# A change to a kernel

A Trainium2 kernel in Tile for eight cores. Each change is traced through the code before it is run; then its result is given, and at the end why.

## The inputs

From the reference program:

~~~python
kernel_name = 'mk_prb_d1_jaxref_r4_10e0ce'
~~~

The reference program's inputs, by name, type and shape, before any split over the cores:

~~~text
L0_attn_x: bfloat16 [2, 2048, 256]
L0_attn_W_in: bfloat16 [256, 1024]
L0_attn_conv_w: bfloat16 [512, 4]
L0_attn_conv_b: bfloat16 [512]
L0_attn_W_x: bfloat16 [512, 96]
L0_attn_W_dt: bfloat16 [64, 512]
L0_attn_b_dt: bfloat16 [512]
L0_attn_A_log: bfloat16 [512, 16]
L0_attn_D: bfloat16 [512]
L0_attn_W_out: bfloat16 [512, 256]
L0_ffn_ln1_g: bfloat16 [256]
L0_ffn_ln1_b: bfloat16 [256]
L0_ffn_ln2_g: bfloat16 [256]
L0_ffn_ln2_b: bfloat16 [256]
L0_ffn_wq: bfloat16 [256, 256]
L0_ffn_bq: bfloat16 [256]
L0_ffn_wk: bfloat16 [256, 256]
L0_ffn_bk: bfloat16 [256]
L0_ffn_wv: bfloat16 [256, 256]
L0_ffn_bv: bfloat16 [256]
L0_ffn_wo: bfloat16 [256, 256]
L0_ffn_bo: bfloat16 [256]
L0_ffn_gate_w: bfloat16 [256, 8]
L0_ffn_gate_b: bfloat16 [8]
L0_ffn_w1: bfloat16 [8, 256, 1024]
L0_ffn_b1: bfloat16 [8, 1024]
L0_ffn_w2: bfloat16 [8, 1024, 256]
L0_ffn_b2: bfloat16 [8, 256]
~~~

## The kernel

This version passes the check below. Parts that the changes do not touch are left out, as marked.

~~~python
from contextlib import ExitStack
import concourse.bass as bass
from concourse import mybir
from concourse.kernels.custom_comms import collective
from concourse.kernels.custom_comms.operand import DstId, remote_transfer
from concourse.kernels.custom_comms.subchip_allgather import NODE, plan
from concourse.libnrt import PhysicalAddress
ACT = mybir.ActivationFunctionType
ALU = mybir.AluOpType
AX = mybir.AxisListType
BF = mybir.dt.bfloat16
F32 = mybir.dt.float32
I32 = mybir.dt.int32
I16 = mybir.dt.int16
U32 = mybir.dt.uint32
EPS = 1e-5
ALPHA2 = 3.75 * 3.75
QUADS = [[0, 1, 2, 3], [4, 5, 6, 7]]
NBLK = 11
def input_shard_spec():
    return {
        "L0_attn_x": ("core_a", None, None),
        "L0_attn_W_dt": (None, ("core_b", "hbm")),
        "L0_attn_b_dt": (("core_b", "hbm"),),
        "L0_attn_A_log": (("core_b", "hbm"), None),
        "L0_attn_D": (("core_b", "hbm"),),
    }
def kernel(tc, ins, outs):
    nc = tc.nc
    P = {k.replace("L0_attn_", "a_").replace("L0_ffn_", "f_"): v for k, v in ins.items()}
    V, S, G, T, SY = nc.vector, nc.scalar, nc.gpsimd, nc.tensor, nc.sync
    with ExitStack() as es:
        p0 = es.enter_context(tc.tile_pool(name="p0", bufs=1))
        att = es.enter_context(tc.tile_pool(name="att", bufs=1))
        ps = es.enter_context(tc.tile_pool(name="ps", bufs=1, space=bass.MemoryType.PSUM))
        mb = es.enter_context(tc.tile_pool(name="mb", bufs=1))
        st_es = ExitStack()
        st = st_es.enter_context(tc.tile_pool(name="st", bufs=1))
        def SP(nm):
            return ps.tile([128, 2, 512], F32, name=nm, tag="S", bufs=2)
        def MP(shape, dt=F32, nm="m"):
            return ps.tile(shape, dt, name=nm, tag="m", bufs=1)
        def YP(shape, dt=F32, nm="y"):
            return ps.tile(shape, dt, name=nm, tag="y", bufs=2)
        def quad_exchange(out, src_of):
            same = plan(4, 0) == plan(4, 1)
            with tc.collective(replica_groups=[list(range(8))], shared_outs=[out], sems=2) as tcc:
                passed = tcc.remote_sem_update_broadcast(tcc.sems[1]).ins
                for arm in tc.SwitchCoreId([mybir.EngineType.Pool], n=NODE if same else 4 * NODE):
                    me = plan(4, arm.node_id_4 & 1)[arm.pa.phys]
                    transfers = []
                    for d, w in enumerate(me.writes):
                        pa = PhysicalAddress.from_phys(w.dst)
                        transfers.append(remote_transfer(dst_ids=[DstId(rid=pa.rid, pnc=pa.pnc)], dma_engine_mask=w.engines,
                                                         remote_sem=tcc.sems[0].sem, src=src_of(d), dst=out[:, me.rank, :]))
                    tcc.remote_dma_fused(transfers)
                tcc.wait_inc(tcc.sems[0], 16, acquire=[out])
                tcc.wait_inc(tcc.sems[1], passed.remote_sem_inc(), acquire=[out])
        ET = mybir.EngineType
# ... lines 60 to 62 left out
        def wload(nm, src, pool, eng, n):
            t = pool.tile([128, 2, n], BF, name=nm)
            eng.dma_start(out=t[:], in_=src.rearrange("(k p) f -> p k f", p=128))
            return t
        def vecload(nm, src, n, eng, pool=p0):
            tb = pool.tile([128, n], BF, name=nm + "b")
            eng.dma_start(out=tb[:], in_=src[:].rearrange("(k p) -> p k", p=128))
            tf = pool.tile([128, n], F32, name=nm)
            return tb, tf
        wq = wload("wq", P["f_wq"][:, :], st, S, 256)
        wk = wload("wk", P["f_wk"][:, :], st, S, 256)
        c4 = SY.partition_id() % 4
        xo = p0.tile([128, 4, 256], BF, name="xo")
        SY.dma_start(out=xo[:], in_=x[0, bass.ds(c4 * 512, 512), :].rearrange("(t p) f -> p t f", p=128))
        xh = st.tile([3, 256], BF, name="xh")
        SY.dma_start(out=xh[:], in_=x[0, bass.ds((c4 * 512 + 2045) % 2048, 3), :])
        win = wload("win", P["a_W_in"][:, :], st, SY, 1024)
        cwb = st.tile([128, 2048], BF, name="cwb")
        SY.dma_start(out=cwb[:], in_=P["a_conv_w"][:, :].rearrange("c j -> (c j)").unsqueeze(0).to_broadcast([128, 2048]))
        g1b, g1 = vecload("g1", P["f_ln1_g"], 2, S)
        b1b, b1v = vecload("b1v", P["f_ln1_b"], 2, S)
        bq_pad = p0.tile([128, 4], BF, name="bq_pad")
# ... lines 85 to 88 left out
        wx = st.tile([128, 4, 96], BF, name="wx")
        S.dma_start(out=wx[:], in_=P["a_W_x"][:, :].rearrange("(k p) f -> p k f", p=128))
        wv = wload("wv", P["f_wv"][:, :], st, SY, 256)
        bv_bc = p0.tile([128, 256], BF, name="bv_bc")
        SY.dma_start(out=bv_bc[:], in_=P["f_bv"][:].unsqueeze(0).to_broadcast([128, 256]))
        wdt = st.tile([64, 128], BF, name="wdt")
        SY.dma_start(out=wdt[:], in_=P["a_W_dt"][:, :])
        Dv_b, Dv = vecload("Dv", P["a_D"], 1, SY)
        bdt_b, bdt = vecload("bdt", P["a_b_dt"], 1, SY)
        alog_b = p0.tile([128, 16], BF, name="alog_b")
        SY.dma_start(out=alog_b[:], in_=P["a_A_log"][:, :])
        bo_bc = p0.tile([128, 256], BF, name="bo_bc")
        SY.dma_start(out=bo_bc[:], in_=P["f_bo"][:].unsqueeze(0).to_broadcast([128, 256]))
        wout = p0.tile([128, 4, 256], BF, name="wout")
        wo_pad = p0.tile([128, 4, 256], BF, name="wo_pad")
        gb_bc = p0.tile([128, 8], BF, name="gb_bc")
        gwb = p0.tile([128, 2, 8], BF, name="gwb")
        b1e = p0.tile([128, 1024], BF, name="b1e")
        b2e = p0.tile([128, 256], BF, name="b2e")
        ident = p0.tile([128, 128], BF, name="ident")
        identf = p0.tile([128, 128], F32, name="identf")
        onesf = p0.tile([128, 128], F32, name="onesf")
        onesb = p0.tile([128, 128], BF, name="onesb")
        V.memset(onesb[:], 1.0)
        V.memset(onesf[:], 1.0)
        G.affine_select(out=ident[:], in_=onesb[:], compare_op=ALU.is_equal, fill=0.0, base=0, pattern=[[-1, 128]], channel_multiplier=1)
        epst = p0.tile([128, 1], F32, name="epst")
        V.memset(epst[:], EPS)
        tiny = p0.tile([128, 1], F32, name="tiny")
        V.memset(tiny[:], 1e-6)
        jk = p0.tile([128, 1], F32, name="jk")
        S.activation(jk[:], epst[:], ACT.Sqrt)
        av0 = ps.tile([128, 2, 256], F32, name="av0")
        V.memset(av0[:], 0.0)
        wqp = st.tile([128, 2, 4, 128], BF, name="wqp")
        wkp = st.tile([128, 2, 4, 128], BF, name="wkp")
        V.memset(wqp[:], 0.0)
        V.memset(wkp[:], 0.0)
        hm = st.tile([3, 4], F32, name="hm")
        hmo = st.tile([3, 1], F32, name="hmo")
        aux1 = p0.tile([128, 1], F32, name="aux1")
        bmask = st.tile([128, 128], BF, name="bmask")
        self4 = p0.tile([128, 4], F32, name="self4")
        bsum4 = p0.tile([128, 4], BF, name="bsum4")
        xnh = st.tile([128, 256], BF, name="xnh")
# ... lines 134 to 143 left out
        pg4 = G.partition_id() % 4
        G.tensor_copy(hmo[:], hm[:, bass.ds(pg4, 1)])
        wu = ps.tile([128, 2, 128], F32, name="wu", tag="y", bufs=2)
        for i in range(60):
            T.matmul(wu[:, i % 2, :], lhsT=ident[:], rhs=ident[:], start=True, stop=True)
        stt = st.tile([128, 21, 6], F32, name="stt")
        mv = p0.tile([128, 21, 2], F32, name="mv")
        sq2 = st.tile([128, 2, 5], F32, name="sq2")
        rr = p0.tile([128, 2, 5], F32, name="rr")
        nn = p0.tile([128, 2, 5], F32, name="nn")
        G.memset(mv[:, 20, :], 1.0)
        def ln_stats(t, src):
            V.bn_stats(out=stt[:, t, :], in_=src)
            V.bn_aggr(out=mv[:, t, :], in_=stt[:, t, :])
        eps2 = p0.tile([128, 1], F32, name="eps2")
        V.memset(eps2[:], EPS * EPS)
        def rstd(sl):
            S.activation(sq2[:, 0, :], mv[:, sl, 1], ACT.Sqrt, bias=epst[:])
            S.activation(sq2[:, 1, :], mv[:, sl, 1], ACT.Sqrt, bias=eps2[:], scale=1.0 + EPS)
            V.reciprocal(rr[:], sq2[:])
            V.scalar_tensor_tensor(nn[:], mv[:, sl, 0].unsqueeze(1).to_broadcast([128, 2, 5]), -1.0, rr[:], ALU.mult, ALU.mult)
        OWN = slice(16, 21)
# ... lines 166 to 171 left out
        V.bn_stats(out=stt[0:3, 20, :], in_=xh[:])
        for t in range(4):
            V.bn_aggr(out=mv[:, 16 + t, :], in_=stt[:, 16 + t, :])
        V.bn_aggr(out=mv[0:3, 20, :], in_=stt[0:3, 20, :])
# ... lines 176 to 178 left out
        wkg = st.tile([128, 2, 512], BF, name="wkg")
        for k in range(2):
            V.tensor_scalar(wkg[:, k, :], wkp[:, k].rearrange("p g c -> p (g c)"), g1[:, k:k + 1], None, ALU.mult)
        wc = [st.tile([128, 2, 512], BF, name=f"wc{j}") for j in range(4)]
        def wcmul(j, eng):
            cwj = cwb[:].rearrange("p (c j) -> p j c", j=4)[:, j, :]
            eng.tensor_tensor(wc[j][:], win[:, :, 0:512], cwj.unsqueeze(1).to_broadcast([128, 2, 512]), ALU.mult)
        qbias = p0.tile([128, 4], F32, name="qbias")
# ... lines 187 to 193 left out
        mblk = st.tile([128, 4, 128], BF, name="mblk")
        def bank_bf(tile):
            return tile[:].rearrange("p a b -> p (a b)").bitcast(BF)[:, 0:1024].rearrange("p (k n) -> p k n", k=2)
        hnTo = st.tile([128, 2, 512], BF, name="hnTo")
        xnTo = st.tile([128, 2, 515], BF, name="xnTo")
        tp = bank_bf(SP("tp"))
        hn = st.tile([128, 4, 256], BF, name="hn")
# ... lines 201 to 207 left out
        kbias = p0.tile([128, 4], F32, name="kbias")
# ... lines 209 to 214 left out
        xn = st.tile([128, 4, 256], BF, name="xn")
# ... lines 216 to 222 left out
        kv0m = st.tile([128, 1600], BF, name="kv0m")
        k13m = st.tile([128, 1536], BF, name="k13m")
        kv0 = att.tile([128, 4, 1600], BF, name="kv0")
        k13 = att.tile([128, 4, 1536], BF, name="k13")
        vm = kv0m[:, 512:1600].rearrange("p (t h c) -> p t h c", t=4, h=16)
        G.memset(vm[:, :, :, 0:1], 1.0)
        def qk_mm(w, g, tile):
            for k in range(2):
                T.matmul(tile, lhsT=w[:, k, g, :], rhs=hnTo[:, k, :], start=(k == 0), stop=(k == 1))
# ... lines 232 to 241 left out
        def kslice(g, kt):
            if g == 0:
                return kv0[:, kt // 4, 128 * (kt % 4):128 * (kt % 4) + 128]
            return k13[:, kt // 4, 512 * (g - 1) + 128 * (kt % 4):512 * (g - 1) + 128 * (kt % 4) + 128]
        def vslice(h, kt):
            c = 512 + 272 * (kt % 4) + 17 * h
            return kv0[:, kt // 4, c:c + 17]
        cvh = st.tile([128, 4], F32, name="cvh")
        V.tensor_copy(cvb[:], cvb_b[:])
        V.tensor_scalar(cvh[:], cvb[:], 0.5, None, ALU.mult)
        wxh = st.tile([128, 4, 96], BF, name="wxh")
        V.tensor_scalar(wxh[:], wx[:], 0.5, None, ALU.mult)
        qT0 = st.tile([128, 4, 512], BF, name="qT0")
        qT = [att.tile([128, 512], BF, name=f"qTa{g}") for g in range(4)]
        tq = st.tile([128, 4, 512], BF, name="tq")
        xso = st.tile([128, 4, 512], BF, name="xso")
        reso = st.tile([128, 4, 512], BF, name="reso")
        G.tensor_copy(identf[:], ident[:])
        cp2 = {}
        def conv_own_tokens(c):
            cp2[c] = YP([128, 512], nm="cps")
            cps = cp2[c][:]
            i = 0
            for j in (2, 3, 0, 1):
                for k in range(2):
                    T.matmul(cps, lhsT=wc[j][:, k, 128 * c:128 * c + 128], rhs=xnTo[:, k, j:j + 512], start=(i == 0), stop=(i == 7))
                    i += 1
        def silu_own_tokens(c):
            cps = cp2[c][:]
            t_ = st.tile([128, 512], BF, name="sit", bufs=2)
            S.activation(t_[:], cps, ACT.Tanh, scale=0.5, bias=cvh[:, c:c + 1])
            V.tensor_scalar(t_[:], t_[:], 1.0, None, ALU.add)
            V.scalar_tensor_tensor(xso[:, c, :], cps, cvb[:, c:c + 1], t_[:], ALU.add, ALU.mult)
        def res_own_tokens(c):
            rp_ = YP([128, 512], nm="rps")
            for k in range(2):
                T.matmul(rp_[:], lhsT=win[:, k, 512 + 128 * c:640 + 128 * c], rhs=xnTo[:, k, 3:515], start=(k == 0), stop=(k == 1))
            yield
            t_ = st.tile([128, 512], BF, name="sit", bufs=2)
            S.activation(t_[:], rp_[:], ACT.Tanh, scale=0.5)
            yield
            V.tensor_scalar(t_[:], t_[:], 1.0, None, ALU.add)
            V.tensor_tensor(reso[:, c, :], rp_[:], t_[:], ALU.mult)
        def qvar(g):
            qm = YP([128, 512], nm="qm")
            T.matmul(qm[:], lhsT=mblk[:, g, :], rhs=qT0[:, g, :], start=True, stop=True)
            V.tensor_tensor(tq[:, g, :], qm[:], qT0[:, g, :], ALU.mult)
        def place_aux(sqt, g, tile_of):
            npad = st.tile([128, 4, 4, 32], BF, name="npad", tag="npad", bufs=4) if tile_of is None else tile_of
            G.memset(npad[:], 0.0)
            V.tensor_scalar(npad[:, :, :, 0], sqt[:, :, 4 * g:4 * g + 4], -1.0, None, ALU.mult)
            pp = MP([128, 512], nm="pp")
            for t in range(4):
                T.matmul(pp[:, 128 * t:128 * t + 128], lhsT=npad[:, t].rearrange("p j c -> p (j c)"), rhs=ident[:], start=True, stop=True)
            V.tensor_tensor(qT[g][:], pp[:], qT0[:, g, :], ALU.add)
        xd_d = nc.dram_tensor("xd_d", [96, 512], BF)
        xg_d = nc.dram_tensor("xg_d", [4, 96, 512], BF)
        oT = att.tile([128, 4, 512], BF, name="oT")
        rlall = p0.tile([128, 4, 16], F32, name="rlall")
        pend = []
        qbd = [att.tile([128, 4, 256], BF, name=f"qbd{i}") for i in range(2)]
        for t_ in qbd:
            G.memset(t_[:], 0.0)
        def spread(s, g):
            for j in range(4):
                V.tensor_copy(qbd[g % 2][32 * j:32 * j + 32, j, :], qT[g][32 * j:32 * j + 32, 256 * s:256 * s + 256])
        def unit_s(s, g, kp):
            out = []
            for pr in range(2):
                sp = SP("sps")
                for i in range(2):
                    T.matmul(sp[:, i, :], lhsT=kslice(g, 2 * kp + i), rhs=qbd[g % 2][:, 2 * pr:2 * pr + 2, :].rearrange("p a t -> p (a t)"), start=True, stop=True)
                pe = att.tile([128, 2, 512], BF, name="pe", bufs=4)
                S.activation(pe[:], sp[:], ACT.Exp)
                out.append(pe)
            pend.append((s, g, kp, out))
            if kp == 2 and (s, g) != (1, 3):
                spread(*((s, g + 1) if g < 3 else (1, 0)))
        def unit_av():
            s, g, kp, pt = pend.pop(0)
            av = av0[:, g % 2, :]
            for i in range(2):
                for j in range(4):
                    T.matmul(av[32 * j:32 * j + 17, :], lhsT=vslice(4 * g + j, 2 * kp + i), rhs=pt[j // 2][:, i, 256 * (j % 2):256 * (j % 2) + 256], start=(kp == 0 and i == 0), stop=(kp == 7 and i == 1))
            if kp == 7:
                norms.append(norm_steps(s, g, av))
        norms = []
        def norm_steps(s, g, av):
# ... lines 330 to 332 left out
            oraw = att.tile([128, 256], F32, name="oraw", bufs=1)
# ... lines 334 to 341 left out
            rpad = att.tile([128, 2, 4, 32], F32, name="rpad", bufs=1)
# ... lines 343 to 350 left out
        g2b, g2 = vecload("g2", P["f_ln2_g"], 2, SY)
        b2b, b2v = vecload("b2v", P["f_ln2_b"], 2, SY)
        xnb = p0.tile([128, 4, 256], F32, name="xnb")
        utri = p0.tile([128, 128], BF, name="utri")
        nhalf = p0.tile([128, 2], F32, name="nhalf")
        gw2 = p0.tile([128, 2, 8], F32, name="gw2")
        gconst = p0.tile([128, 8], F32, name="gconst")
        iota8 = p0.tile([128, 8], F32, name="iota8")
        iotan = p0.tile([128, 512], I16, name="iotan")
        iotab = p0.tile([128, NBLK], F32, name="iotab")
        iotap = p0.tile([128, NBLK], F32, name="iotap")
        ohz = p0.tile([128, 4, 128], BF, name="ohz")
        def own_residual():
            for t in range(4):
                V.tensor_scalar(xnb[:, t, :], xo[:, t, :], mv[:, 16 + t, 0:1], rr[:, 0, t:t + 1], ALU.subtract, ALU.mult)
            G.tensor_tensor(xnb[:], xnb[:], bo_bc[:].unsqueeze(1).to_broadcast([128, 4, 256]), ALU.add)
        def late_constants():
# ... lines 368 to 383 left out
            gwf = st.tile([128, 2, 8], F32, name="gwf")
            b2bc = st.tile([128, 2, 128], F32, name="b2bc")
# ... lines 386 to 426 left out
        sq = st.tile([128, 4, 16], F32, name="sq")
# ... lines 428 to 449 left out
        unit_av()
        xdp = MP([96, 512])
        for c in range(4):
            T.matmul(xdp[:], lhsT=wxh[:, c, :], rhs=xso[:, c, :], start=(c == 0), stop=(c == 3))
        xd = st.tile([96, 512], BF, name="xd")
        V.tensor_copy(xd[:], xdp[:])
        SY.dma_start(out=xd_d[:, :], in_=xd[:])
        xs = p0.tile([128, 4, 512], BF, name="xs")
        sres = p0.tile([128, 4, 512], BF, name="sres")
        collective(tc, "AllGather", ALU.bypass, QUADS, [xd_d[:, :]], [xg_d[:, :, :]])
        quad_exchange(xs[:], lambda d: xso[:, d, :])
        for d_, s_ in ((Dv, Dv_b), (bdt, bdt_b)):
            V.tensor_copy(d_[:], s_[:])
        Dvh = p0.tile([128, 1], F32, name="Dvh")
        V.tensor_scalar(Dvh[:], Dv[:], 0.5, None, ALU.mult)
        An = p0.tile([128, 16], F32, name="An")
        S.activation(An[:], alog_b[:], ACT.Exp)
        V.tensor_scalar(An[:], An[:], -1.0, None, ALU.mult)
        for _ in late_constants():
            pass
        m1.close()
        dt = p0.tile([128, 2048], F32, name="dt")
        dtx = p0.tile([128, 2048], BF, name="dtx")
        def dt_front():
            dtr = st.tile([64, 4, 512], BF, name="dtr")
            SY.dma_start(out=dtr[:], in_=xg_d[:, 0:64, :].rearrange("r p t -> p r t"))
            for q in range(4):
                dps = YP([128, 512], nm="dps")
                T.matmul(dps[:], lhsT=wdt[:], rhs=dtr[:, q, :], start=True, stop=True)
                if q % 2:
                    yield
                    S.activation(dt[:, 512 * q - 512:512 * q], dprev[:], ACT.Softplus, bias=bdt[:])
                    S.activation(dt[:, 512 * q:512 * q + 512], dps[:], ACT.Softplus, bias=bdt[:])
                dprev = dps
        def dtx_half(cp):
            V.scalar_tensor_tensor(dtx[:, 1024 * cp:1024 * cp + 1024], dt[:, 1024 * cp:1024 * cp + 1024], 0.5, xs[:, 2 * cp:2 * cp + 2, :].rearrange("p a t -> p (a t)"), ALU.mult, ALU.mult)
        carry = p0.tile([128, 16], F32, name="carry")
        ypt = {}
        MB = {}
        def m_l(c, n):
            bct = [mb.tile([128, 1024], BF, name=f"bc{b}", bufs=(2, 3)[b]) for b in range(2)]
            MB[(c, n)] = bct
            for b in range(2):
                SY.dma_start(out=bct[b][:].rearrange("p (r t) -> p r t", r=2), in_=xg_d[2 * c:2 * c + 2, 64 + 16 * b + n, :].unsqueeze(0).to_broadcast([128, 2, 512]))
        def m_a(c, n):
            sl = slice(1024 * c, 1024 * c + 1024)
            bct = MB[(c, n)]
            dA = mb.tile([128, 1024], F32, name="dA", bufs=2)
            S.activation(dA[:], dt[:, sl], ACT.Exp, scale=An[:, n:n + 1])
            dB = mb.tile([128, 1024], BF, name="dB", bufs=2)
            G.tensor_tensor(dB[:], dtx[:, sl], bct[0][:], ALU.mult)
            MB[(c, n)] = (bct, dA, dB)
        def m_b(c, n):
            bct, dA, dB = MB[(c, n)]
            hh = mb.tile([128, 1024], BF, name="hh", bufs=2)
            V.tensor_tensor_scan(hh[:], dA[:], dB[:], 0.0 if c == 0 else carry[:, n:n + 1], ALU.mult, ALU.add)
            if c < 1:
                G.tensor_copy(carry[:, n:n + 1], hh[:, 1023:1024])
            hc = mb.tile([128, 1024], BF, name="hc", bufs=3)
            (G if n % 4 == 3 else V).tensor_tensor(hc[:], hh[:], bct[1][:], ALU.mult)
            MB[(c, n)] = hc
        def m_c(c, n):
            if n == 0:
                ypt[c] = [YP([128, 512], nm="yps") for _ in range(2)]
            hc = MB.pop((c, n))
            for h in range(2):
                T.matmul(ypt[c][h][:], lhsT=ident[:], rhs=hc[:, 512 * h:512 * h + 512], start=(n == 0), stop=(n == 15))
            if n == 15:
                for h in range(2):
                    q = 2 * c + h
                    yt = mb.tile([128, 512], BF, name="yt", tag="yt", bufs=1)
                    V.scalar_tensor_tensor(yt[:], xs[:, q, :], Dvh[:], ypt[c][h][:], ALU.mult, ALU.add)
                    V.scalar_tensor_tensor(sres[:, q, :], yt[:], 0.5, sres[:, q, :], ALU.mult, ALU.mult)
        ACC = [xnb[:, 2 * s:2 * s + 2, :] for s in range(2)]
        D = {}
        def TP(s, shape, dt=F32, nm="tpm"):
            if s == 0:
                return MP(shape, dt, nm=nm)
            return ps.tile(shape, dt, name=nm, tag="S", bufs=2)
        def warm(s, n):
            if s == 1:
                for _ in range(n):
                    T.matmul(av0[:, 0, :], lhsT=ident[:], rhs=oT[:, 0, 0:256], start=True, stop=True)
        def pre(s):
            x1 = mm.tile([128, 2, 256], F32, name="x1", bufs=1)
            z = mm.tile([128, 2, 256], F32, name="z", bufs=1)
            zT = mm.tile([128, 2, 256], F32, name="zT", bufs=1)
            sto = mm.tile([128, 2, 6], F32, name="sto")
            mvo = mm.tile([128, 2, 2], F32, name="mvo")
            op = TP(s, [128, 2, 256], nm="op")
            for t in range(2):
                for g in range(4):
                    T.matmul(op[:, t, :], lhsT=oT[:, g, 256 * s + 128 * t:256 * s + 128 * t + 128], rhs=wo_pad[:, g, :], start=(g == 0), stop=(g == 3))
            yield 1
            V.tensor_tensor(x1[:], op[:], xnb[:, 2 * s:2 * s + 2, :], ALU.add)
            for t in range(2):
                V.bn_stats(out=sto[:, t, :], in_=x1[:, t, :])
                V.bn_aggr(out=mvo[:, t, :], in_=sto[:, t, :])
            warm(s, 16)
            r2 = mm.tile([128, 2], F32, name="r2")
            V.tensor_scalar(r2[:], mvo[:, :, 1], EPS, None, ALU.add)
            G.tensor_tensor(r2[:], r2[:], nhalf[:], ALU.pow)
            for _ in range(4):
                yield
            for t in range(2):
                V.tensor_scalar(z[:, t, :], x1[:, t, :], mvo[:, t, 0:1], r2[:, t:t + 1], ALU.subtract, ALU.mult)
                G.tensor_copy(zb[:, 2 * s + t, :], z[:, t, :])
            for _ in range(3):
                yield
            ztp = TP(s, [128, 2, 256], nm="ztp")
            for t in range(2):
                for k in range(2):
                    T.transpose(ztp[:, k, 128 * t:128 * t + 128], z[:, t, 128 * k:128 * k + 128], identf[:])
            warm(s, 4)
            yield 1
            V.tensor_copy(zT[:], ztp[:])
            xr = ACC[s]
            G.tensor_tensor(xr, x1[:], xo[:, 2 * s:2 * s + 2, :], ALU.add)
            for _ in range(3):
                yield
            lgp = TP(s, [128, 2, 8], nm="lgp")
            for t in range(2):
                for k in range(2):
                    T.matmul(lgp[:, t, :], lhsT=zT[:, k, 128 * t:128 * t + 128], rhs=gw2[:, k, :], start=(k == 0), stop=(k == 1))
            warm(s, 8)
            yield 1
            lg = mm.tile([128, 2, 8], F32, name="lg")
            V.tensor_tensor(lg[:], lgp[:], gconst[:].unsqueeze(1).to_broadcast([128, 2, 8]), ALU.add)
            mx8 = mm.tile([128, 2, 8], F32, name="mx8")
            ix8 = mm.tile([128, 2, 8], U32, name="ix8")
            for t in range(2):
                V.max(out=mx8[:, t, :], in_=lg[:, t, :])
                V.max_index(out=ix8[:, t, :], in_max=mx8[:, t, :], in_values=lg[:, t, :])
            idxf = mm.tile([128, 2], F32, name="idxf")
            V.tensor_copy(idxf[:], ix8[:, :, 0])
            oh = ohz[:, 2 * s:2 * s + 2, 0:8]
            V.tensor_tensor(oh, iota8[:].unsqueeze(1).to_broadcast([128, 2, 8]), idxf[:].unsqueeze(2).to_broadcast([128, 2, 8]), ALU.is_equal)
            yield
        def route():
            rkp = TP(1, [128, 5, 8], nm="rkp")
            for t in range(4):
                for u in range(t):
                    T.matmul(rkp[:, t, :], lhsT=onesb[:], rhs=ohz[:, u, 0:8], start=(u == 0), stop=False)
                T.matmul(rkp[:, t, :], lhsT=utri[:], rhs=ohz[:, t, 0:8], start=(t == 0), stop=True)
            for u in range(4):
                T.matmul(rkp[:, 4, :], lhsT=onesb[:], rhs=ohz[:, u, 0:8], start=(u == 0), stop=(u == 3))
            warm(1, 20)
            rk = mm.tile([128, 5, 8], F32, name="rk")
            V.tensor_copy(rk[:], rkp[:])
            ni = mm.tile([128, 8], I32, name="ni")
            V.tensor_scalar(ni[:], rk[:, 4, :], 127.0, None, ALU.add)
            V.tensor_single_scalar(ni[:], ni[:], 7, ALU.arith_shift_right)
            nb = mm.tile([128, 8], F32, name="nb")
            V.tensor_copy(nb[:], ni[:])
            ex = mm.tile([128, 8], F32, name="ex")
            V.tensor_tensor_scan(ex[:], onesf[:, 0:8], nb[:], 0.0, ALU.mult, ALU.add)
            V.tensor_tensor(ex[:], ex[:], nb[:], ALU.subtract)
            pa = mm.tile([128, 4, 8], F32, name="pa")
            V.scalar_tensor_tensor(pa[:], ex[:].unsqueeze(1).to_broadcast([128, 4, 8]), 128.0, rk[:, 0:4, :], ALU.mult, ALU.add)
            V.tensor_tensor(pa[:], pa[:], ohz[:, :, 0:8], ALU.mult)
            pos = mm.tile([128, 3, 4], F32, name="pos")
            V.tensor_reduce(pos[:, 0, :], pa[:], AX.X, ALU.add)
            for c in range(1, 3):
                V.tensor_scalar(pos[:, c, :], pos[:, 0, :], -512.0 * c, None, ALU.add)
            cmp = mm.tile([128, NBLK, 8], F32, name="cmp")
            V.tensor_tensor(cmp[:], iotab[:].unsqueeze(2).to_broadcast([128, NBLK, 8]), ex[:].unsqueeze(1).to_broadcast([128, NBLK, 8]), ALU.is_ge)
            eb = mm.tile([128, NBLK], F32, name="eb")
            V.tensor_reduce(eb[:], cmp[:], AX.X, ALU.add)
            V.tensor_scalar(eb[:], eb[:], -1.0, None, ALU.add)
            ebi = mm.tile([128, NBLK], I32, name="ebi")
            V.tensor_copy(ebi[:], eb[:])
            eoh = mm.tile([128, NBLK], BF, name="eoh")
            V.tensor_scalar(eoh[:], eb[:], iotap[:, 0:1], None, ALU.is_equal)
            _, ereg = nc.values_load_multi_w_load_instructions(ebi[0:1, 0:NBLK], engines=[ET.PE], min_val=0, max_val=7)
            bp = MP([128, 8, NBLK], nm="bp")
            for f in range(8):
                T.matmul(bp[:, f, :], lhsT=b1e[:, 128 * f:128 * f + 128], rhs=eoh[:], start=True, stop=True)
            blkb = mm.tile([128, 8, NBLK], F32, name="blkb")
            V.tensor_copy(blkb[:], bp[:])
            XT = mm.tile([128, 2, 128 * NBLK], BF, name="XT")
            for c in range(3):
                w = min(512, 128 * NBLK - 512 * c)
                pds = [att.tile([128, 2, 512], BF, name="pd", tag="pe", bufs=4) for _ in range(2)]
                for t in range(4):
                    V.tensor_scalar(pds[t // 2][:, t % 2, 0:w], iotan[:, 0:w], pos[:, c, t:t + 1], None, ALU.is_equal)
                xp = SP("xp")
                for k in range(2):
                    for t in range(4):
                        T.matmul(xp[:, k, 0:w], lhsT=zb[:, t, 128 * k:128 * k + 128], rhs=pds[t // 2][:, t % 2, 0:w], start=(t == 0), stop=(t == 3))
                for k in range(2):
                    S.activation(XT[:, k, 512 * c:512 * c + w], xp[:, k, 0:w], ACT.Identity, scale=g2[:, k:k + 1], bias=b2v[:, k:k + 1])
            D[0] = (ereg, blkb, XT, pos)
        def places():
            ereg, blkb, XT, pos = D[0]
            dg = mm.tile([128, 4, 128], F32, name="dg", tag="zT", bufs=1)
            for t in range(4):
                G.tensor_scalar(dg[:, t, :], identf[:], pos[:, 0, t:t + 1], 1.0, ALU.mult, ALU.mult)
            pbp = YP([128, 512], nm="pbp")
            ohp = YP([128, 512], nm="ohp")
            for t in range(4):
                T.matmul(pbp[:, 128 * t:128 * t + 128], lhsT=onesf[:], rhs=dg[:, t, :], start=True, stop=True)
                T.matmul(ohp[:, 128 * t:128 * t + 128], lhsT=ohz[:, t, :], rhs=ident[:], start=True, stop=True)
            posb = mm.tile([128, 512], F32, name="posb", tag="z", bufs=1)
            S.activation(posb[:], pbp[:], ACT.Copy)
            S.activation(OUT["ohT"][:], ohp[:], ACT.Copy)
            D[1] = posb
        def place_rows(q):
            V.tensor_scalar(OUT["PT"][q], D[1][:], iotap[:, q:q + 1], None, ALU.is_equal)
        def moe():
            ereg, blkb, XT, pos = D[0]
            ysb = OUT["ysb"]
            def up(b):
                mp = SP("mp")
                for f in range(8):
                    for k in range(2):
                        T.matmul(mp[:, f // 4, 128 * (f % 4):128 * (f % 4) + 128], lhsT=w1[:, bass.ds(ereg[b], 1), k, 128 * f:128 * f + 128].rearrange("p a f -> p (a f)"), rhs=XT[:, k, 128 * b:128 * b + 128], start=(k == 0), stop=(k == 1))
                mid = mb.tile([128, 8, 128], BF, name="mid", tag="hh", bufs=2)
                V.tensor_tensor(mid[:], mp[:].rearrange("p h (f c) -> p (h f) c", f=4), blkb[:, :, b].unsqueeze(2).to_broadcast([128, 8, 128]), ALU.add)
                S.activation(mid[:], mid[:], ACT.Relu)
                return mid
            def down(b, mid):
                yp = YP([128, 256], nm="ypy")
                for f in range(8):
                    T.matmul(yp[:], lhsT=mid[:, f, :], rhs=w2[:, bass.ds(ereg[b], 1), f, :].rearrange("p a f -> p (a f)"), start=(f == 0), stop=(f == 7))
                V.tensor_copy(ysb[:, b, :], yp[:])
            prev = None
            for b in range(NBLK + 1):
                cur = up(b) if b < NBLK else None
                if b == 0:
                    places()
                if prev is not None:
                    down(b - 1, prev)
                    place_rows(b - 1)
                prev = cur
        def finish(t):
            ohT, ysb, PT = OUT["ohT"], OUT["ysb"], OUT["PT"]
            tsl = slice(128 * t, 128 * t + 128)
            fp = TP(1, [128, 256], nm="fp")
            for c in range(4):
                T.matmul(fp[:], lhsT=yo[:, c, tsl], rhs=wout[:, c, :], start=(c == 0), stop=False)
            T.matmul(fp[:], lhsT=ohT[:, tsl], rhs=b2e[:], start=False, stop=False)
            for q in range(NBLK):
                T.matmul(fp[:], lhsT=PT[q][:, tsl], rhs=ysb[:, q, :], start=False, stop=(q == NBLK - 1))
            oo = mm.tile([128, 256], BF, name="oo", bufs=2)
            V.tensor_tensor(oo[:], fp[:], ACC[t // 2][:, t % 2, :], ALU.add)
            ev = evs[t]
            with tc.collective(replica_groups=[list(range(8))], shared_outs=[ev], sems=1) as cc:
                (recv,) = cc.sems
                cc.remote_dma_broadcast_einops(ev, oo[:], remote_sem=recv, repeat="R p f -> S p R f")
                cc.wait_inc(recv, 16, acquire=[ev])
            SY.dma_start(out=outs[0][:, :, :].rearrange("b (c t p) f -> t p (b c) f", c=4, t=4)[t], in_=ev)
        def redo_with_max():
            own_residual()
            for g in range(4):
                for j in range(4):
                    V.memset(qT[g][32 * j:32 * j + 1, :], 0.0)
            for g in range(4):
                mx = mm.tile([128, 4, 4], F32, name="mx", bufs=2)
                for sl in range(2):
                    spread(sl, g)
                    for j in range(4):
                        for t in range(2):
                            mr = mm.tile([128, 4], F32, name="mr", bufs=2)
                            for r in range(4):
                                sp = MP([128, 512], nm="mxp")
                                T.matmul(sp[:], lhsT=qbd[g % 2][:, j, 128 * t:128 * t + 128], rhs=kv0[:, r, 0:512] if g == 0 else k13[:, r, 512 * g - 512:512 * g], start=True, stop=True)
                                V.tensor_reduce(mr[:, r:r + 1], sp[:], AX.X, ALU.max)
                            V.tensor_reduce(mx[:, 2 * sl + t, j:j + 1], mr[:], AX.X, ALU.max)
                npad = att.tile([128, 4, 4, 32], BF, name="npadm", tag="pe", bufs=4)
                G.memset(npad[:], 0.0)
                V.tensor_scalar(npad[:, :, :, 0], mx[:], -1.0, None, ALU.mult)
                pp = MP([128, 512], nm="ppm")
                for t in range(4):
                    T.matmul(pp[:, 128 * t:128 * t + 128], lhsT=npad[:, t].rearrange("p j c -> p (j c)"), rhs=ident[:], start=True, stop=True)
                V.tensor_tensor(qT[g][:], pp[:], qT[g][:], ALU.add)
            spread(0, 0)
            for u in range(64):
                unit_s(*units[u])
                unit_av()
                if norms:
                    for _ in norms.pop(0):
                        pass
        def front():
            for q in range(4):
                yield from res_own_tokens(q)
            quad_exchange(sres[:], lambda d: reso[:, d, :])
            yield
            yield from dt_front()
            dtx_half(0)
            yield
            dtx_half(1)
            yield
            ready.append(1)
        ready = []
        mu = [(c, n) for c in range(2) for n in range(16)]
        mi = [0]
        def mstep():
            i = mi[0]
            if i < 32:
                m_l(*mu[i])
            if 1 <= i < 33:
                m_a(*mu[i - 1])
            if 2 <= i < 34:
                m_b(*mu[i - 2])
            if 4 <= i < 36:
                m_c(*mu[i - 4])
            mi[0] += 1
        fr = front()
        tail = None
        m0 = None
        s0 = None
        started = []
        held = {"n": None, "s": None}
        END = object()
        wl = None
        def pump():
            nonlocal s0
            did = False
            if norms and not held["s"]:
                did = True
                held["n"] = next(norms[0], END)
                if held["n"] is END:
                    norms.pop(0)
                    held["n"] = None
            if s0 is not None and not held["n"]:
                did = True
                held["s"] = next(s0, END)
                if held["s"] is END:
                    s0, held["s"] = None, None
            return did
        m2 = ExitStack()
        m2.enter_context(tc.manual_schedule(engines={ET.DVE, ET.Activation, ET.PE}))
        for u in range(4, 64):
# ... lines 783 to 786 left out
            for _ in range(2):
                if fr is not None and next(fr, END) is END:
                    fr = None
                    st_es.close()
                    wp = es.enter_context(tc.tile_pool(name="wp", bufs=1))
                    mm = es.enter_context(tc.tile_pool(name="mm", bufs=1))
                    w1 = wp.tile([128, 8, 2, 1024], BF, name="w1")
                    w2 = wp.tile([128, 8, 8, 256], BF, name="w2")
                    wl = list(range(8))
                    zb = mm.tile([128, 4, 256], BF, name="zb")
            if wl and u % 2 and u > 16:
                e = wl.pop(0)
                SY.dma_start(out=w1[:, e], in_=P["f_w1"][e].rearrange("(k p) f -> p k f", p=128))
                SY.dma_start(out=w2[:, e], in_=P["f_w2"][e].rearrange("(k p) f -> p k f", p=128))
            if ready and m0 is None:
                m0 = u
            if m0 is not None and mi[0] < 36 * (u - m0 + 1) / (65 - m0):
                mstep()
            if u >= 34 and not norms and not started:
                started.append(1)
                s0 = pre(0)
            unit_av()
            pump()
        unit_av()
        m2.close()
        while pump():
            pass
        while mi[0] < 36:
            mstep()
        yo = dt[:, 0:1024].bitcast(BF).rearrange("p (c t) -> p c t", c=4)
        quad_exchange(yo, lambda d: sres[:, d, :])
        OUT = {"ohT": mm.tile([128, 512], BF, name="ohT"), "ysb": mm.tile([128, NBLK, 256], BF, name="ysb")}
        pt4 = [mb.tile([128, 4, 512], BF, name="PTa", tag="dA", bufs=2) for _ in range(2)]
        pt2 = [mb.tile([128, 2, 512], BF, name="PTb", tag="hc", bufs=3) for _ in range(2)]
        OUT["PT"] = [pt4[q // 4][:, q % 4, :] for q in range(8)] + [pt2[(q - 8) // 2][:, q % 2, :] for q in range(8, NBLK)]
        for _ in pre(1):
            pass
        rng = mm.tile([128, 64], F32, name="rng")
        rlf = rlall[:].rearrange("p t h -> p (t h)")
        V.tensor_scalar(rng[:], rlf, 2.0 ** -80, None, ALU.is_ge)
        V.scalar_tensor_tensor(rng[:], rlf, 2.0 ** 80, rng[:], ALU.is_le, ALU.mult)
        cnt = mm.tile([128, 1], F32, name="cnt")
        V.tensor_reduce(cnt[:], rng[:], AX.X, ALU.add)
        cntp = MP([128, 1], nm="cntp")
        T.matmul(cntp[:], lhsT=onesf[:], rhs=cnt[:], start=True, stop=True)
        bad = mm.tile([128, 1], I32, name="bad")
        V.tensor_scalar(bad[:], cntp[:], 128.0 * 64 - 0.5, None, ALU.is_lt)
        route()
        moe()
        badr = nc.values_load(bad[0:1, 0:1], min_val=0, max_val=1)
        with tc.If(badr > 0):
            redo_with_max()
            for sl in range(2):
                for _ in pre(sl):
                    pass
            route()
            moe()
        evs = [xs[:].rearrange("p a t -> p (a t)").rearrange("p (r f) -> p r f", r=8), dtx[:].rearrange("p (r f) -> p r f", r=8),
               dt[:, 1024:2048].bitcast(BF).rearrange("p (r f) -> p r f", r=8), sres[:].rearrange("p a t -> p (a t)").rearrange("p (r f) -> p r f", r=8)]
        for t in range(4):
            finish(t)
~~~

## The check

Each version is built for the chip and then run in the instruction-level simulator with its race detector on. The run must end, and the outputs must be finite and agree with the reference within bounds. A version can fail by a data race, a semaphore race, a deadlock, NaN or inf, wrong values, a read of memory that it has not written, or a refusal by the build. The simulator fills memory that was never written with NaN and refuses most reads of bytes that still belong to an earlier tile. Tile gives a tile its slot at its first write; tiles of one tag take their slots in the order in which the code first writes them, while other ready work may be reordered; a deadlock over slots is found when the kernel is built. The race detector takes semaphore waits and drains, with what follows from them, as order. Queue order serves between TensorE's matmuls and transposes, except in the row-tile case below; on another engine it does not order a compute instruction's write after an earlier compute instruction's read, whatever the distance. It also counts as data races, when nothing orders them, two engines on one PSUM bank and 32-partition quadrant, reads included; two matmuls from different row tiles of one tiling mode into one bank and quadrant; and two Pool instructions in which different Q7 cores both read or both write the same 16 partitions, the cores being counted from each operand's start partition. A wait on an engine's compute instruction covers its earlier compute instructions. Most reads of SBUF or PSUM bytes last written under another tensor's name are refused, padding included.

## Change 1, to the kernel above

~~~diff
--- before.py
+++ after.py
@@ -16,6 +16,7 @@
 EPS = 1e-5
 ALPHA2 = 3.75 * 3.75
 QUADS = [[0, 1, 2, 3], [4, 5, 6, 7]]
+NFIX = 9
 NBLK = 11
 def input_shard_spec():
     return {
@@ -585,6 +586,7 @@
             oh = ohz[:, 2 * s:2 * s + 2, 0:8]
             V.tensor_tensor(oh, iota8[:].unsqueeze(1).to_broadcast([128, 2, 8]), idxf[:].unsqueeze(2).to_broadcast([128, 2, 8]), ALU.is_equal)
             yield
+        CH = ((0, 512), (512, 512), (1024, 128), (1152, 256))
         def route():
             rkp = TP(1, [128, 5, 8], nm="rkp")
             for t in range(4):
@@ -604,13 +606,6 @@
             ex = mm.tile([128, 8], F32, name="ex")
             V.tensor_tensor_scan(ex[:], onesf[:, 0:8], nb[:], 0.0, ALU.mult, ALU.add)
             V.tensor_tensor(ex[:], ex[:], nb[:], ALU.subtract)
-            pa = mm.tile([128, 4, 8], F32, name="pa")
-            V.scalar_tensor_tensor(pa[:], ex[:].unsqueeze(1).to_broadcast([128, 4, 8]), 128.0, rk[:, 0:4, :], ALU.mult, ALU.add)
-            V.tensor_tensor(pa[:], pa[:], ohz[:, :, 0:8], ALU.mult)
-            pos = mm.tile([128, 3, 4], F32, name="pos")
-            V.tensor_reduce(pos[:, 0, :], pa[:], AX.X, ALU.add)
-            for c in range(1, 3):
-                V.tensor_scalar(pos[:, c, :], pos[:, 0, :], -512.0 * c, None, ALU.add)
             cmp = mm.tile([128, NBLK, 8], F32, name="cmp")
             V.tensor_tensor(cmp[:], iotab[:].unsqueeze(2).to_broadcast([128, NBLK, 8]), ex[:].unsqueeze(1).to_broadcast([128, NBLK, 8]), ALU.is_ge)
             eb = mm.tile([128, NBLK], F32, name="eb")
@@ -621,48 +616,95 @@
             eoh = mm.tile([128, NBLK], BF, name="eoh")
             V.tensor_scalar(eoh[:], eb[:], iotap[:, 0:1], None, ALU.is_equal)
             _, ereg = nc.values_load_multi_w_load_instructions(ebi[0:1, 0:NBLK], engines=[ET.PE], min_val=0, max_val=7)
+            pa = mm.tile([128, 4, 8], F32, name="pa")
+            V.scalar_tensor_tensor(pa[:], ex[:].unsqueeze(1).to_broadcast([128, 4, 8]), 128.0, rk[:, 0:4, :], ALU.mult, ALU.add)
+            V.tensor_tensor(pa[:], pa[:], ohz[:, :, 0:8], ALU.mult)
+            pos = mm.tile([128, 4, 4], F32, name="pos")
+            V.tensor_reduce(pos[:, 0, :], pa[:], AX.X, ALU.add)
+            for c in range(1, 4):
+                V.tensor_scalar(pos[:, c, :], pos[:, 0, :], -float(CH[c][0]), None, ALU.add)
             bp = MP([128, 8, NBLK], nm="bp")
             for f in range(8):
                 T.matmul(bp[:, f, :], lhsT=b1e[:, 128 * f:128 * f + 128], rhs=eoh[:], start=True, stop=True)
             blkb = mm.tile([128, 8, NBLK], F32, name="blkb")
             V.tensor_copy(blkb[:], bp[:])
             XT = mm.tile([128, 2, 128 * NBLK], BF, name="XT")
-            for c in range(3):
-                w = min(512, 128 * NBLK - 512 * c)
-                pds = [att.tile([128, 2, 512], BF, name="pd", tag="pe", bufs=4) for _ in range(2)]
+            D[0] = (ereg, blkb, XT, pos)
+            over = mm.tile([128, 1], F32, name="over")
+            V.tensor_tensor(over[:], ex[:, 7:8], nb[:, 7:8], ALU.add)
+            D[4] = over
+        def select(c):
+            o, w = CH[c]
+            pos = D[0][3]
+            pds = [att.tile([128, 2, w], BF, name="pd", tag="pe", bufs=4) for _ in range(2)]
+            for t in range(4):
+                V.tensor_scalar(pds[t // 2][:, t % 2, :], iotan[:, 0:w], pos[:, c, t:t + 1], None, ALU.is_equal)
+            return pds
+        def gather_mm(dst, k, pds, t, w):
+            T.matmul(dst, lhsT=zb[:, t, 128 * k:128 * k + 128], rhs=pds[t // 2][:, t % 2, 0:w], start=(t == 0), stop=(t == 3))
+        def gather_out(k, c, src):
+            o, w = CH[c]
+            S.activation(D[0][2][:, k, o:o + w], src, ACT.Identity, scale=g2[:, k:k + 1], bias=b2v[:, k:k + 1])
+        def gather(c):
+            o, w = CH[c]
+            pds = select(c)
+            xp = SP("xp")
+            for k in range(2):
                 for t in range(4):
-                    V.tensor_scalar(pds[t // 2][:, t % 2, 0:w], iotan[:, 0:w], pos[:, c, t:t + 1], None, ALU.is_equal)
-                xp = SP("xp")
-                for k in range(2):
-                    for t in range(4):
-                        T.matmul(xp[:, k, 0:w], lhsT=zb[:, t, 128 * k:128 * k + 128], rhs=pds[t // 2][:, t % 2, 0:w], start=(t == 0), stop=(t == 3))
-                for k in range(2):
-                    S.activation(XT[:, k, 512 * c:512 * c + w], xp[:, k, 0:w], ACT.Identity, scale=g2[:, k:k + 1], bias=b2v[:, k:k + 1])
-            D[0] = (ereg, blkb, XT, pos)
-        def places():
-            ereg, blkb, XT, pos = D[0]
+                    gather_mm(xp[:, k, 0:w], k, pds, t, w)
+            for k in range(2):
+                gather_out(k, c, xp[:, k, 0:w])
+        def side_groups():
+            groups = []
+            pos = D[0][3]
             dg = mm.tile([128, 4, 128], F32, name="dg", tag="zT", bufs=1)
             for t in range(4):
                 G.tensor_scalar(dg[:, t, :], identf[:], pos[:, 0, t:t + 1], 1.0, ALU.mult, ALU.mult)
-            pbp = YP([128, 512], nm="pbp")
-            ohp = YP([128, 512], nm="ohp")
-            for t in range(4):
-                T.matmul(pbp[:, 128 * t:128 * t + 128], lhsT=onesf[:], rhs=dg[:, t, :], start=True, stop=True)
-                T.matmul(ohp[:, 128 * t:128 * t + 128], lhsT=ohz[:, t, :], rhs=ident[:], start=True, stop=True)
             posb = mm.tile([128, 512], F32, name="posb", tag="z", bufs=1)
-            S.activation(posb[:], pbp[:], ACT.Copy)
-            S.activation(OUT["ohT"][:], ohp[:], ACT.Copy)
             D[1] = posb
+            pds1 = select(1)
+            hold = {}
+            def new(nm):
+                def f():
+                    hold["t"] = MP([128, 512], nm=nm)
+                return f
+            for k in range(2):
+                groups.append((new("xpk"), [lambda t=t, k=k: gather_mm(hold["t"][:], k, pds1, t, 512) for t in range(4)], lambda k=k: gather_out(k, 1, hold["t"][:])))
+            groups.append((new("pbp"), [lambda t=t: T.matmul(hold["t"][:, 128 * t:128 * t + 128], lhsT=onesf[:], rhs=dg[:, t, :], start=True, stop=True) for t in range(4)], lambda: S.activation(posb[:], hold["t"][:], ACT.Copy)))
+            groups.append((new("ohp"), [lambda t=t: T.matmul(hold["t"][:, 128 * t:128 * t + 128], lhsT=ohz[:, t, :], rhs=ident[:], start=True, stop=True) for t in range(4)], lambda: S.activation(OUT["ohT"][:], hold["t"][:], ACT.Copy)))
+            def c2_new():
+                hold["p2"] = select(2)
+                hold["t"] = MP([128, 512], nm="xp2")
+            def c2_out():
+                for k in range(2):
+                    gather_out(k, 2, hold["t"][:, 128 * k:128 * k + 128])
+            groups.append((c2_new, [lambda t=t, k=k: gather_mm(hold["t"][:, 128 * k:128 * k + 128], k, hold["p2"], t, 128) for k in range(2) for t in range(4)], c2_out))
+            for sl in range(2):
+                def wmm(sl, t, c):
+                    tt = 2 * sl + t
+                    T.matmul(hold["t"][:, 256 * t:256 * t + 256], lhsT=yo[:, c, 128 * tt:128 * tt + 128], rhs=wout[:, c, :], start=(c == 0), stop=(c == 3))
+                groups.append((new("yw"), [lambda sl=sl, t=t, c=c: wmm(sl, t, c) for t in range(2) for c in range(4)],
+                               lambda sl=sl: V.tensor_tensor(ACC[sl], hold["t"][:].rearrange("p (t f) -> p t f", t=2), ACC[sl], ALU.add)))
+            return groups
         def place_rows(q):
             V.tensor_scalar(OUT["PT"][q], D[1][:], iotap[:, q:q + 1], None, ALU.is_equal)
-        def moe():
+        def moe(blocks, groups):
             ereg, blkb, XT, pos = D[0]
             ysb = OUT["ysb"]
+            rows = list(range(NBLK)) if groups else []
             def up(b):
                 mp = SP("mp")
-                for f in range(8):
-                    for k in range(2):
-                        T.matmul(mp[:, f // 4, 128 * (f % 4):128 * (f % 4) + 128], lhsT=w1[:, bass.ds(ereg[b], 1), k, 128 * f:128 * f + 128].rearrange("p a f -> p (a f)"), rhs=XT[:, k, 128 * b:128 * b + 128], start=(k == 0), stop=(k == 1))
+                alloc, mms, evac = groups.pop(0) if groups else (None, [], None)
+                mms = list(mms)
+                if alloc:
+                    alloc()
+                for i in range(16):
+                    f, k = i // 2, i % 2
+                    T.matmul(mp[:, f // 4, 128 * (f % 4):128 * (f % 4) + 128], lhsT=w1[:, bass.ds(ereg[b], 1), k, 128 * f:128 * f + 128].rearrange("p a f -> p (a f)"), rhs=XT[:, k, 128 * b:128 * b + 128], start=(k == 0), stop=(k == 1))
+                    if k and mms:
+                        mms.pop(0)()
+                if evac:
+                    evac()
                 mid = mb.tile([128, 8, 128], BF, name="mid", tag="hh", bufs=2)
                 V.tensor_tensor(mid[:], mp[:].rearrange("p h (f c) -> p (h f) c", f=4), blkb[:, :, b].unsqueeze(2).to_broadcast([128, 8, 128]), ALU.add)
                 S.activation(mid[:], mid[:], ACT.Relu)
@@ -673,21 +715,21 @@
                     T.matmul(yp[:], lhsT=mid[:, f, :], rhs=w2[:, bass.ds(ereg[b], 1), f, :].rearrange("p a f -> p (a f)"), start=(f == 0), stop=(f == 7))
                 V.tensor_copy(ysb[:, b, :], yp[:])
             prev = None
-            for b in range(NBLK + 1):
-                cur = up(b) if b < NBLK else None
-                if b == 0:
-                    places()
+            for i, b in enumerate(blocks):
+                cur = up(b)
                 if prev is not None:
-                    down(b - 1, prev)
-                    place_rows(b - 1)
-                prev = cur
+                    down(*prev)
+                if i >= 3:
+                    for _ in range(3):
+                        if rows:
+                            place_rows(rows.pop(0))
+                prev = (b, cur)
+            down(*prev)
         def finish(t):
             ohT, ysb, PT = OUT["ohT"], OUT["ysb"], OUT["PT"]
             tsl = slice(128 * t, 128 * t + 128)
             fp = TP(1, [128, 256], nm="fp")
-            for c in range(4):
-                T.matmul(fp[:], lhsT=yo[:, c, tsl], rhs=wout[:, c, :], start=(c == 0), stop=False)
-            T.matmul(fp[:], lhsT=ohT[:, tsl], rhs=b2e[:], start=False, stop=False)
+            T.matmul(fp[:], lhsT=ohT[:, tsl], rhs=b2e[:], start=True, stop=False)
             for q in range(NBLK):
                 T.matmul(fp[:], lhsT=PT[q][:, tsl], rhs=ysb[:, q, :], start=False, stop=(q == NBLK - 1))
             oo = mm.tile([128, 256], BF, name="oo", bufs=2)
@@ -800,7 +842,7 @@
                 SY.dma_start(out=w2[:, e], in_=P["f_w2"][e].rearrange("(k p) f -> p k f", p=128))
             if ready and m0 is None:
                 m0 = u
-            if m0 is not None and mi[0] < 36 * (u - m0 + 1) / (65 - m0):
+            if m0 is not None and mi[0] < 36 * (u - m0 + 1) / (62 - m0):
                 mstep()
             if u >= 34 and not norms and not started:
                 started.append(1)
@@ -831,16 +873,30 @@
         T.matmul(cntp[:], lhsT=onesf[:], rhs=cnt[:], start=True, stop=True)
         bad = mm.tile([128, 1], I32, name="bad")
         V.tensor_scalar(bad[:], cntp[:], 128.0 * 64 - 0.5, None, ALU.is_lt)
+        G.memset(OUT["ysb"][:, NFIX:NBLK, :], 0.0)
         route()
-        moe()
+        gather(0)
+        extra = mm.tile([128, 1], I32, name="extra")
+        V.tensor_scalar(extra[:], D[4][:], float(NFIX) + 0.5, None, ALU.is_gt)
+        V.tensor_tensor(extra[:], extra[:], bad[:], ALU.max)
+        moe(range(NFIX), side_groups())
+        extrar = nc.values_load(extra[0:1, 0:1], min_val=0, max_val=1)
         badr = nc.values_load(bad[0:1, 0:1], min_val=0, max_val=1)
-        with tc.If(badr > 0):
-            redo_with_max()
-            for sl in range(2):
-                for _ in pre(sl):
-                    pass
-            route()
-            moe()
+        with tc.If(extrar > 0):
+            with tc.If(badr > 0) as again:
+                redo_with_max()
+                for sl in range(2):
+                    for _ in pre(sl):
+                        pass
+                keep = dict(D)
+                route()
+                gather(0)
+                gather(3)
+                moe(range(NBLK), side_groups())
+                D.update(keep)
+            with again.Else():
+                gather(3)
+                moe(range(NFIX, NBLK), [])
         evs = [xs[:].rearrange("p a t -> p (a t)").rearrange("p (r f) -> p r f", r=8), dtx[:].rearrange("p (r f) -> p r f", r=8),
                dt[:, 1024:2048].bitcast(BF).rearrange("p (r f) -> p r f", r=8), sres[:].rearrange("p a t -> p (a t)").rearrange("p (r f) -> p r f", r=8)]
         for t in range(4):
~~~

### Trace

1. The hunks, in order.
- `NFIX = 9`: a constant.
- `CH`: four column ranges of XT, 512 + 512 + 128 + 256 = 1408 = 128·11.
- `route()`: the `pa`/`pos` block moves below the register load. `pos` grows from 3·4 to 4·4 floats, `XT` is allocated but no longer filled here, and `over` is new.
- `select`, `gather_mm`, `gather_out`, `gather`: use tags `pe` (4 slots) and `S` (2 slots).
- `side_groups`: uses tags `zT`, `z`, `m` (1 slot), `pe`, and reads `yo`, `wout`, `ACC`.
- `moe(blocks, groups)`: interleaves one group per block.
- `finish`: loses the `yo` matmuls and starts with the `ohT` one.
- `mstep` pacing: 65 becomes 62.
- Tail: a `ysb` memset, `gather(0)`, `extra`, nine fixed blocks, and a nested If/Else with `keep = dict(D)` and `D.update(keep)`.

2. Do the XT columns arrive before use? `gather(0)` writes 0..511, which covers blocks 0 to 3. Group 0 runs in `up(0)` (chunk 1, k=0) and group 1 in `up(1)` (k=1), giving columns 512..1023 for blocks 4 to 7. Groups 2 and 3 are `pbp` and `ohp`. Group 4 runs in `up(4)` and writes columns 1024..1151, read by block 8. Groups 5 and 6 are `yw`, and blocks 7 and 8 have none. All writes are traced before their readers; this closes.

3. Do the groups run to completion inside one block? Sixteen trips have eight with `k == 1`, so eight pops. Groups hold 4 or 8 matmuls. Then `evac()` runs. The next `alloc` takes the single `m` slot only after that evacuation, and nothing in the evacuation needs a later `m` tile. `hold["t"]` is read when the lambda is called, so each group sees its own tile. Closed.

4. Can the `pe` slots jam? `gather(0)` takes two, `select(1)` two, and `select(2)` in `up(4)` two more. The last pair reuses the slots of `gather(0)`, whose last readers are matmuls before block 0. Inside the slot `w` is 512, 128 or 256, and only those bytes are read. `iotan` is 512 wide, so no index exceeds it. Closed.

5. Are accumulation groups safe in their banks? `yw` holds two halves of 256 fp32 in one bank, started one after another: `t` is the outer loop, so half 0 finishes its four matmuls before half 1's start. By the Trainium skill's PSUM page a start clears the bits of the whole bank but not the data, so half 0's completed sum stays. `xp2` runs k outer, t inner, likewise complete before the second start. The interleaved `mp` tile is another tile and thus another bank. Closed.

6. Are the new operands legal? ScalarE reads PSUM and writes SBUF; VectorE reads one PSUM input plus `ACC` in SBUF for `yw`; GpSimd's memset is on SBUF `ysb`. `V.tensor_tensor(extra[:], extra[:], bad[:], ALU.max)` has two int32 SBUF inputs holding 0 or 1, exact in fp32. Closed.

7. Does the residual stay right? Before, `yo`·`wout` was added in `fp`; now it goes into `ACC[sl]` once per `moe` with groups. On redo, `own_residual()` rewrites `xnb` and `pre` rewrites `ACC`, so the second `side_groups` adds once more onto a fresh value. In the Else, `groups` is empty, so nothing is added twice. Closed.

8. Are the row selectors complete? `rows` has 11 entries; trips i = 3, 4, 5 place three each and i = 6 places two. `posb` is written in `up(2)`, before i = 3. Blocks 9 and 10 of `ysb` are zero unless extra blocks run, and `finish` reads all 11. Finite. The pacing change only makes `mstep` earlier; `while mi[0] < 36` catches the rest. Closed.

9. What does the Else read? It calls `gather(3)`, which reads `D[0][3]` (`pos`) and writes `D[0][2]` (`XT`), and `moe(range(NFIX, NBLK), [])`, which reads `blkb`, `XT` and `ereg[9]`, `ereg[10]`. After `D.update(keep)` these are the tiles of the first `route()`. As Python values that is the intended set, and at run time only one arm executes.

10. What slots do those tiles hold? `mm = es.enter_context(tc.tile_pool(name="mm", bufs=1))`, and `pos`, `blkb`, `XT` carry no `bufs` of their own, so each tag has one slot. The If arm calls `route()` again, creating a second `pos`, `blkb` and `XT` of the same tags. The second `pos` is first written by `V.tensor_reduce(pos[:, 0, :], pa[:], AX.X, ALU.add)` inside the If arm. That write needs the slot, which is freed by the release of the first `pos`.

11. When is the first `pos` released? A tile's release depends on all its accessors. Its last accessors are the four `is_equal` instructions of `select(3)` in the Else arm, traced after the If arm. So the second `pos` waits for instructions in the Else. The If arm is scheduled as a discrete unit and the Else follows directly, so none of the Else's instructions can be placed before the If arm's. The second `pos` waits for the release, the release waits for the Else, and the Else waits for the If arm. That is a cycle. The same holds for `blkb` and for `XT`, whose first version is still read by `up(9)` and `up(10)`.

12. Did the version before have it? There the If was the last to call `route()`, and after it only `OUT`, `ACC`, `yo` and the like were read; the first `pos`, `blkb`, `XT` had their last readers in the first `moe()`. `keep` is what stretches their lives past the second allocation. Could run-time exclusivity of the arms rescue it? The slots are handed out while the kernel is built, over one traced order with both arms in it, and no printed line gives either arm its own slots.

13. Do other tiles share the trouble? `over`, `ex`, `nb`, `ebi` of the first route are last read before the If. `posb` and `dg` are not read in the Else because `rows` is empty. `ereg` is registers, not slots. `bad` and `extra` are allocated once. Only `pos`, `blkb` and `XT` are affected.

14. Weighing: the arithmetic, PSUM use and chunk order hold. The fault is certain in the traced order and independent of the input data: single-slot tiles allocated again in the If arm while the Else arm still uses the old ones. It is met when the kernel is built, before any simulation, first at `pos`. The forecast is a deadlock over slots; the residual doubt is whether the builder treats the two arms' slot states apart.

Verdict before the run: it deadlocks (chance of passing: 14 in 100).

### Result

The version deadlocked.

~~~text
concourse.bass_interp.DeadlockException: Deadlock detected!
Tile pos_8858 (needed by I-8859, InstTensorReduce from kernel.py::623) is waiting for a slot of tag 'pos' (without tag= or offset=, a tile's tag is its name) of pool 'mm' (bufs=1); all of that tag's slots are held by pos_5883.
Tile blkb_8872 (needed by I-8873, InstTensorCopy from kernel.py::630) is waiting for a slot of tag 'blkb' (without tag= or offset=, a tile's tag is its name) of pool 'mm' (bufs=1); all of that tag's slots are held by blkb_5897.
If the tiles on a line above must be live at the same time, raise bufs= for their tag or give some of them another tag.
Core 0, ins I-8860, InstTensorScalarPtr from kernel.py::625 deadlocked waiting for instruction I-8859, InstTensorReduce from kernel.py::623 to complete in instruction I-8860
Core 0, ins I-8861, InstTensorScalarPtr from kernel.py::625 deadlocked waiting for instruction I-8859, InstTensorReduce from kernel.py::623 to complete in instruction I-8861
Core 0, ins I-8879, InstTensorScalarPtr from kernel.py::641 deadlocked waiting for instruction I-8859, InstTensorReduce from kernel.py::623 to complete in instruction I-8879
Core 0, ins I-8880, InstTensorScalarPtr from kernel.py::641 deadlocked waiting for instruction I-8859, InstTensorReduce from kernel.py::623 to complete in instruction I-8880
Core 0, ins I-8881, InstTensorScalarPtr from kernel.py::641 deadlocked waiting for instruction I-8879, InstTensorScalarPtr from kernel.py::641 to start in instruction I-8881
Core 0, ins I-8882, InstTensorScalarPtr from kernel.py::641 deadlocked waiting for instruction I-8879, InstTensorScalarPtr from kernel.py::641 to start in instruction I-8882
Core 0, ins I-8884, InstMatmult fr
~~~

## Trying a fix

Steps 10 and 11 found this: `pos_8858` (I-8859) and `blkb_8872` (I-8873) wait on the single slots of `pos_5883` and `blkb_5897`; the message is cut. Two top-level Ifs, extra blocks first, end those tiles, and `XT`, before the second `route()`, without another buffer.

~~~diff
--- before.py
+++ after.py
@@ -879,23 +879,19 @@
         extra = mm.tile([128, 1], I32, name="extra")
         V.tensor_scalar(extra[:], D[4][:], float(NFIX) + 0.5, None, ALU.is_gt)
-        V.tensor_tensor(extra[:], extra[:], bad[:], ALU.max)
         moe(range(NFIX), side_groups())
         extrar = nc.values_load(extra[0:1, 0:1], min_val=0, max_val=1)
         badr = nc.values_load(bad[0:1, 0:1], min_val=0, max_val=1)
         with tc.If(extrar > 0):
-            with tc.If(badr > 0) as again:
-                redo_with_max()
-                for sl in range(2):
-                    for _ in pre(sl):
-                        pass
-                keep = dict(D)
-                route()
-                gather(0)
-                gather(3)
-                moe(range(NBLK), side_groups())
-                D.update(keep)
-            with again.Else():
-                gather(3)
-                moe(range(NFIX, NBLK), [])
+            gather(3)
+            moe(range(NFIX, NBLK), [])
+        with tc.If(badr > 0):
+            redo_with_max()
+            for sl in range(2):
+                for _ in pre(sl):
+                    pass
+            route()
+            gather(0)
+            gather(3)
+            moe(range(NBLK), side_groups())
         evs = [xs[:].rearrange("p a t -> p (a t)").rearrange("p (r f) -> p r f", r=8), dtx[:].rearrange("p (r f) -> p r f", r=8),
                dt[:, 1024:2048].bitcast(BF).rearrange("p (r f) -> p r f", r=8), sres[:].rearrange("p a t -> p (a t)").rearrange("p (r f) -> p r f", r=8)]
~~~

Every reader of the first `pos`, `blkb` and `XT` now lies before the If that allocates them again, so no release waits on a later arm. The redo still rebuilds all eleven blocks and a fresh `ACC`. No tile or byte is added. The remaining risk is a second fault hidden behind the build error, in the interleaved groups, the slots of tag `pe` or the order of the two Ifs; the printed code shows none, so a pass is likelier than not. Chance of passing: 77 in 100.

The patched version passed the check.

The run confirms that the slots free up once the extra blocks come before the redo; the patched version was not run on a chip. The patch cures the fault. It gives up the single outer test: `badr` is now tested even when no extra block is needed, and when both conditions hold, blocks 9 and 10 run twice. `bufs=2` on the three tags would be another place, if SBUF has room; that was not tried.

## Why change 1 failed

The rule comes from Tile's release by all accessors: with one slot per tag, a tile's last reader has to be traced where it can run before the next tile's first write, and a tile written before an `If` and read in one of its arms keeps its slot until the whole `If`/`Else` ends. Before the change, the first `pos`, `blkb` and `XT` had their last readers in the first `moe()`, ahead of the second `route()`.

On a chip. The build stops while the instructions are being ordered, so no program exists and nothing reaches a chip.

The trace in hindsight. Steps 10 and 11 decided it: a one-slot tag, and a first tile still read in the Else arm.

Step 11 is right that the four `is_equal` instructions of `select(3)` are the last accessors of the first `pos`: `moe(range(NFIX, NBLK), [])` unpacks `pos` but issues no instruction on it.

Step 4 leaves out that `unit_s` also uses the `pe` tag; what it says of the reuse is right, and its conclusion stands.

Step 13 gives a wrong reason for `dg`. The empty `rows` keeps only `posb` from being read in the Else, through `place_rows`. `dg` is read only by the `pbp` matmuls of `side_groups()`, which the Else does not call. The step's conclusion stands.

The result settles the doubt left in step 14: the arms do not get separate slots. The patched version drops `keep` and the Else, so that question no longer arises in it.

To carry over. When a change makes code after a second call of an allocating function read the first call's tiles, as `D.update(keep)` does for an Else arm, check that each tag's `bufs` can hold both generations, and count a tile written before an `If` and read in either arm as holding its slot until the whole `If`/`Else` ends.
